# A change to a kernel

A Trainium2 kernel in raw Bass. Each change is traced through the code before it is run; then its result is given, and at the end why.

## The inputs

From the reference program:

~~~python
kernel_name = 'mk_macaron_d1_jaxref_r8_f661d2'
_drawn_inputs = setup_inputs
def setup_inputs(seed: int=0):
    np.random.seed(seed)
    _w = jnp.asarray
    def _L0_attn_setup():
        import jax, jax.numpy as jnp
        import numpy as np
        W_SEG = 256
        R = 4
        H = 16
        key = jax.random.key(seed)
        k0, k1, k2 = jax.random.split(key, 3)
        B, S, Hid = (2, 1024, 128)
        X = jax.random.normal(k0, (B, S, Hid), dtype=jnp.float32)
        Wq = jax.random.normal(k1, (Hid, Hid), dtype=jnp.float32) * 0.02
        bq = jnp.zeros((Hid,), jnp.float32)
        Wkv = jax.random.normal(k2, (Hid, 2 * Hid), dtype=jnp.float32) * 0.02
        bkv = jnp.zeros((2 * Hid,), jnp.float32)
        return {'X': X, 'Wq': Wq, 'bq': bq, 'Wkv': Wkv, 'bkv': bkv}
    _L0_attn_in = _L0_attn_setup()
    def _L0_ffn_setup():
        import jax, jax.numpy as jnp
        import numpy as np
        B, S, D, H, E = (4, 256, 128, 512, 8)
        key = jax.random.key(seed)
        ks = jax.random.split(key, 8)
        s_d = 1.0 / np.sqrt(D)
        s_h = 1.0 / np.sqrt(H)
        return {'x': jax.random.normal(ks[0], (B, S, D), dtype=jnp.float32), 'gate_w': jax.random.uniform(ks[1], (E, D), jnp.float32, -s_d, s_d), 'gate_b': jax.random.uniform(ks[2], (E,), jnp.float32, -s_d, s_d), 'w1': jax.random.uniform(ks[3], (E, H, D), jnp.float32, -s_d, s_d), 'b1': jax.random.uniform(ks[4], (E, H), jnp.float32, -s_d, s_d), 'w2': jax.random.uniform(ks[5], (E, D, H), jnp.float32, -s_h, s_h), 'b2': jax.random.uniform(ks[6], (E, D), jnp.float32, -s_h, s_h)}
    _L0_ffn_in = _L0_ffn_setup()
    _d = {'L0_attn_X': _L0_attn_in['X'], 'L0_attn_Wq': _L0_attn_in['Wq'], 'L0_attn_bq': _L0_attn_in['bq'], 'L0_attn_Wkv': _L0_attn_in['Wkv'], 'L0_attn_bkv': _L0_attn_in['bkv'], 'L0_ffn_gate_w': _L0_ffn_in['gate_w'], 'L0_ffn_gate_b': _L0_ffn_in['gate_b'], 'L0_ffn_w1': _L0_ffn_in['w1'], 'L0_ffn_b1': _L0_ffn_in['b1'], 'L0_ffn_w2': _L0_ffn_in['w2'], 'L0_ffn_b2': _L0_ffn_in['b2']}
    _x0 = _d['L0_attn_X']
    _d['L0_attn_X'] = jax.random.normal(jax.random.fold_in(jax.random.key(seed), 1), (32, 256, 128), dtype=_x0.dtype)
    del _x0
    return _d
def setup_inputs(seed=0):
    import zlib
    import numpy as np
    out = dict(_drawn_inputs(seed))
    spreads = {'L0_attn_bq': (0.0, 0.8), 'L0_attn_bkv': (0.0, 0.1)}
    factors = {'L0_attn_Wq': 8.0, 'L0_attn_Wkv': 2.919}
    for name, (base, spread) in spreads.items():
        noise = np.random.default_rng([zlib.crc32(name.encode()), seed]).standard_normal(out[name].shape)
        drawn = base * np.exp(spread * noise) if base else spread * noise
        out[name] = jnp.asarray(drawn.astype(out[name].dtype))
    for name, factor in factors.items():
        out[name] = (out[name] * factor).astype(out[name].dtype)
    return out
~~~

## The kernel

This version passes the check below. Parts that the changes do not touch are left out, as marked.

~~~python
from contextlib import ExitStack
import numpy as np
import concourse.bass as bass
from concourse import mybir
ALU = mybir.AluOpType
ACT = mybir.ActivationFunctionType
AX = mybir.AxisListType
ENGINE = mybir.EngineType
F32 = mybir.dt.float32
BF16 = mybir.dt.bfloat16
I32 = mybir.dt.int32
U32 = mybir.dt.uint32
P = 128
HEADS, HEAD_DIM, R = 16, 8, 4
CLASS_HEADS = HEADS // R
CLASS_CH = CLASS_HEADS * HEAD_DIM
ROWS = CLASS_HEADS // 2
PAIR = 2 * (HEAD_DIM + 1)
TOKENS_MAX = 8192
REGION = TOKENS_MAX // P + 1
SLOTS_MAX = 40
C_IDENT, C_TRI, C_IOTA, C_LOWER, C_HEAD, C_SLOT, C_REGION, C_EXPERT, C_END = (
    0, 128, 256, 264, 336, 340, 380, 388, 396)
def shape_constants(experts):
    c = np.zeros((P, C_END), np.float32)
    k = np.arange(P)
    c[:, C_IDENT:C_IDENT + P] = k[:, None] == k[None, :]
    c[:, C_TRI:C_TRI + P] = k[:, None] < k[None, :]
    e = np.arange(experts)
    c[:, C_IOTA:C_IOTA + experts] = e - experts
    c[:, C_LOWER:C_LOWER + (experts + 1) * experts] = (e[None, :] < np.arange(experts + 1)[:, None]).reshape(1, -1)
    c[:, C_HEAD:C_HEAD + CLASS_HEADS] = (k[:, None] % CLASS_CH) // HEAD_DIM == np.arange(CLASS_HEADS)[None, :]
    c[:, C_SLOT:C_SLOT + SLOTS_MAX] = np.arange(SLOTS_MAX)
    c[:, C_REGION:C_REGION + experts] = (1 + e * REGION) * P
    c[:, C_EXPERT:C_EXPERT + experts] = e
    return c
def macaron_kernel(nc, x, w_qkv, b_qkv, gate_w, gate_b, w1, b1, w2, b2, consts, out):
    TOKENS, D = x.shape
    E = gate_w.shape[1]
    HID = w1.shape[2]
    HC = HID // P
    CHUNKS = TOKENS // (P * R)
    TILES = TOKENS // P
    groups = {(0, 0): (0, 2), (0, 1): (2, 4), (0, 2): (6, 6), (0, 3): (12, 4),
              (1, 0): (0, 4), (1, 1): (4, 4), (1, 2): (8, 4), (1, 3): (12, 4)}
    phases = list(groups)
    phase_no = {k: i for i, k in enumerate(phases)}
    LAST = 3
    QUAD, QUADS = 4, 10
    RING = QUAD * QUADS
    WORK = TILES + E - 1
    SLOTS = -(-WORK // QUAD) * QUAD
    spans = {}
    for f in range(2):
        at = 0
        for g in range(1, LAST + 1):
            known = sum(groups[f, g]) * R
            end = WORK if g == LAST else (known - (E - 1)) // QUAD * QUAD
            spans[f, g] = (at, end)
            at = end
    list_no = {k: i for i, k in enumerate(spans)}
    def table_slots(k):
        return -(-spans[k][1] // QUAD) * QUAD - spans[k][0]
    W = D + 8
    C_MEAN, C_RSTD, C_TOKEN = D, D + 1, D + 7
    STATS = 6
    OUT_W = D + STATS
    NOBODY = 1 << 20
    PACK = HID + HC + D
    WEIGHT_SLOTS = 6
    AHEAD = 2
    DEEP = 4
    HIDDEN = 3
    SEQ = P // 2
    EPS = 1e-5
    SCALE = float(1.0 / np.sqrt(HEAD_DIM))
    QKV = 3 * CLASS_CH
    QKVG = QKV + E
    TG_MAX = max(chunks for _, chunks in groups.values()) * R
    sorted_rows = nc.dram_tensor("sorted_rows", ((1 + E * REGION) * P, W), F32, kind="Internal").ap()
    sorted_tiles = sorted_rows.rearrange("(n p) w -> n p w", p=P)
    x1 = nc.dram_tensor("x1", (TOKENS, OUT_W), F32, kind="Internal").ap()
    x_chunks = x.rearrange("(c p r) d -> p c r d", p=P, r=R)
    x1_chunks = x1.rearrange("(c p r) d -> p c r d", p=P, r=R)
    norms = {**{("ffn0", at): chunks for (f, _), (at, chunks) in groups.items() if f == 0},
             ("attn", 0): 3, ("attn", 3): CHUNKS - 3,
             **{("ffn1", at): chunks for (f, _), (at, chunks) in groups.items() if f == 1}}
    norm_no = {step: i for i, step in enumerate(norms)}
    TN_MAX = max(norms.values()) * R
    STEPS = range(-3, CHUNKS + 2)
    stream = [("ffn0", c) for c in range(CHUNKS)]
    for j in STEPS:
        stream += [("attn", j + 3)] * (j + 3 < CHUNKS)
    stream_no = {step: n for n, step in enumerate(stream)}
    def stream_bank(n):
        return n % 2 if stream[n][0] == "ffn0" else 0
    UNDER_WAY = 3
    pool_order = []
    for f in range(2):
        early = [("rows", (f, g), t) for g in range(LAST) for t in range(groups[f, g][1] * R)]
        final = [("rows", (f, LAST), t) for t in range(groups[f, LAST][1] * R)]
        outs = [("out", f, i) for i in range(WORK)]
        ahead = (0, 14)[f]
        pool_order += early + outs[:ahead] + final + outs[ahead:]
    pool_no = {item: q for q, item in enumerate(pool_order)}
    RANK_TILE = 12
    def number(f, i):
        return f * WORK + i
    def ring(f, i):
        return (f * SLOTS + i) % RING
    def quad_of(f, i):
        return (f * SLOTS + i) // QUAD % QUADS
    def quad_count(f, i):
        q = (f * SLOTS + i) // QUAD
        return sum(min(QUAD, WORK - (m * QUAD) % SLOTS) for m in range(q % QUADS, q + 1, QUADS))
    def ring_before(f, i):
        s = f * SLOTS + i + QUAD - 1 - RING
        if s < 0:
            return None
        return (s // SLOTS, min(s % SLOTS, WORK - 1))
    with ExitStack() as ctx:
        def sb(name, shape, dt=F32):
            return ctx.enter_context(nc.sbuf_tensor(name, shape, dt))
        def sem(name):
            return ctx.enter_context(nc.semaphore(name))
        bank = [ctx.enter_context(nc.psum_tensor(f"bank{i}", [P, 512], F32)) for i in range(2)]
        classes = ctx.enter_context(nc.psum_tensor("classes", [P, R, 512], F32))
        bank += [classes[:, r, :] for r in range(R)]
        bank += [ctx.enter_context(nc.psum_tensor(f"bank{i}", [P, 512], F32)) for i in range(6, 8)]
        cst = sb("cst", [P, C_END])
        ident = cst[:, C_IDENT:C_IDENT + P]
        expert_iota = cst[:, C_IOTA:C_IOTA + E]
        lower = cst[:, C_LOWER:C_LOWER + (E + 1) * E].rearrange("p (i e) -> p i e", e=E)
        head_mask = cst[:, C_HEAD:C_HEAD + CLASS_HEADS]
        slot_iota = cst[:, C_SLOT:C_SLOT + SLOTS_MAX]
        region_row = cst[:, C_REGION:C_REGION + E]
        expert_no = cst[:, C_EXPERT:C_EXPERT + E]
        tri = sb("tri", [P, P], BF16)
        ones = sb("ones", [P, P], BF16)
        average = sb("average", [P, P])
        eps = sb("eps", [P, 1])
        w_pack = sb("w_pack", [P, E, PACK])
        w2_sb = sb("w2_sb", [P, E, HC, D])
        gate_sb = sb("gate_sb", [P, E])
        gate_b_sb = sb("gate_b_sb", [P, E])
        wqkv_sb = sb("wqkv_sb", [P, R, QKV])
        bqkv_sb = sb("bqkv_sb", [P, R, QKV])
        gate_c = sb("gate_c", [P, E])
        gate_mean = sb("gate_mean", [P, E])
        wqkv_c = sb("wqkv_c", [P, R, QKVG])
        gate_rows = sb("gate_rows", [P, E])
        gate_by_class = sb("gate_by_class", [P, R, E])
        x_sb = sb("x_sb", [P, CHUNKS * R, W])
        token_no = x_sb[:].bitcast(I32)[:, :, C_TOKEN]
        filler = sb("filler", [P, W])
        filler_no = filler[:].bitcast(I32)[:, C_TOKEN:C_TOKEN + 1]
        stats_sb = sb("stats_sb", [P, CHUNKS * R, STATS])
        stats = {"ffn0": stats_sb[:], "attn": x_sb[:, :, D:D + STATS], "ffn1": stats_sb[:]}
        rstd_a = sb("rstd_a", [P, CHUNKS * R])
        mean = x_sb[:, :, C_MEAN]
        rstd = {"attn": rstd_a[:], "ffn0": x_sb[:, :, C_RSTD], "ffn1": x_sb[:, :, C_RSTD]}
        diff = sb("diff", [P, TN_MAX])
        square = sb("square", [P, TN_MAX])
        m2 = sb("m2", [P, TN_MAX])
        var = sb("var", [P, TN_MAX])
        std = sb("std", [P, TN_MAX])
        xc_T = sb("xc_T", [P, 2, R, P])
        raw = sb("raw", [P, TG_MAX, E])
        raw_x1 = sb("raw_x1", [P, CHUNKS * R, E])
        att_T = sb("att_T", [P, P])
        logits = sb("logits", [P, TG_MAX, E])
        top = sb("top", [P, TG_MAX])
        hit = sb("hit", [P, TG_MAX, E])
        first = sb("first", [P, TG_MAX])
        onehot = sb("onehot", [P, TG_MAX, E], BF16)
        place = sb("place", [P, TG_MAX, E])
        rows_f = sb("rows_f", [P, TG_MAX])
        rows = {k: sb(f"rows_{k[0]}{k[1]}", [P, groups[k][1] * R], U32) for k in phases}
        next_row = {k: sb(f"next_row_{k[0]}{k[1]}", [P, E]) for k in phases}
        next_tile = sb("next_tile", [P, E])
        ready_i = sb("ready_i", [P, E], I32)
        ready = sb("ready", [P, E])
        before_m = sb("before_m", [P, E + 1, E])
        before = sb("before", [P, E + 1])
        shift_by = sb("shift_by", [P, E])
        reached = sb("reached", [P, SLOTS_MAX, E + 1])
        chosen = sb("chosen", [P, SLOTS_MAX, E])
        tile_m = sb("tile_m", [P, SLOTS_MAX, E])
        expert_m = sb("expert_m", [P, SLOTS_MAX, E])
        tile_f = sb("tile_f", [P, SLOTS_MAX])
        expert_f = sb("expert_f", [P, SLOTS_MAX])
        used = sb("used", [P, E])
        tile_of = [sb(f"tile_of{f}", [P, SLOTS], I32) for f in range(2)]
        expert_of = [sb(f"expert_of{f}", [P, SLOTS], I32) for f in range(2)]
        pad_row = [sb(f"pad_row{f}", [P, E], I32) for f in range(2)]
        tile_rows = sb("tile_rows", [P, RING, W])
        tile_no = tile_rows[:].bitcast(U32)[:, :, C_TOKEN:C_TOKEN + 1]
        y_rows = sb("y_rows", [P, RING, OUT_W])
        stage_w = sb("stage_w", [P, WEIGHT_SLOTS, PACK])
        x_stage = sb("x_stage", [P, DEEP, D])
        xT = sb("xT", [P, DEEP, P])
        hT = sb("hT", [P, HIDDEN, HC, P])
        residual = sb("residual", [P, 3, D])
        V_SLOTS = 3
        qkv = sb("qkv", [P, R, QKV])
        qk = sb("qk", [P, 2, R, CLASS_CH])
        q_T = sb("q_T", [P, P])
        k_by_head = sb("k_by_head", [P, CLASS_HEADS, P])
        v_pairs = sb("v_pairs", [P, V_SLOTS, R, ROWS, 2, PAIR])
        row_max = sb("row_max", [P, R * CLASS_HEADS])
        probs = sb("probs", [P, 2, R, CLASS_HEADS * SEQ])
        probsT = sb("probsT", [P, R * ROWS, P])
        inv_sum = sb("inv_sum", [P, R * CLASS_HEADS])
        attended = sb("attended", [P, 2, R * CLASS_HEADS, HEAD_DIM])
        consts_loaded, weights_loaded = sem("consts_loaded"), sem("weights_loaded")
        x_loaded = [sem(f"x_loaded{c}") for c in range(CHUNKS)]
        pack_loaded, w2_loaded = sem("pack_loaded"), sem("w2_loaded")
        average_made, eps_made = sem("average_made"), sem("eps_made")
        means_done, centred = sem("means_done"), sem("centred")
        gate_rows_loaded, gate_ready = sem("gate_rows_loaded"), sem("gate_ready")
        att_T_done, att_T_copied = sem("att_T_done"), sem("att_T_copied")
        numbered = sem("numbered")
        fillers_made, fillers_stored = sem("fillers_made"), sem("fillers_stored")
        blocks_cleared = sem("blocks_cleared")
        v_done = sem("v_done")
        var_ready, std_ready, rstd_ready = sem("var_ready"), sem("std_ready"), sem("rstd_ready")
        xc_done, xc_copied = sem("xc_done"), sem("xc_copied")
        logits_done, logits_taken = sem("logits_done"), sem("logits_taken")
        onehot_ready, ranks_done = sem("onehot_ready"), sem("ranks_done")
        routed, tabled = sem("routed"), sem("tabled")
        landed = [sem(f"landed{s}") for s in range(UNDER_WAY)]
        pads_stored = sem("pads_stored")
        rows_loaded = [sem(f"rows_loaded{q}") for q in range(QUADS)]
        w_staged = [sem(f"w_staged{w}") for w in range(WEIGHT_SLOTS)]
        x_staged, xT_done, xT_copied = sem("x_staged"), sem("xT_done"), sem("xT_copied")
        h_done, relu_done = sem("h_done"), sem("relu_done")
        y_done, residual_ready, y_ready = sem("y_done"), sem("residual_ready"), sem("y_ready")
        y_summed = sem("y_summed")
        qkv_done, qkv_scaled, qk_ready, v_ready = sem("qkv_done"), sem("qkv_scaled"), sem("qk_ready"), sem("v_ready")
        qkT_done, q_ready, k_ready = sem("qkT_done"), sem("q_ready"), sem("k_ready")
        scores_done, shifted, exp_done = sem("scores_done"), sem("shifted"), sem("exp_done")
        probsT_done, probsT_copied = sem("probsT_done"), sem("probsT_copied")
        ctx_done, ctx_used, x2_ready = sem("ctx_done"), sem("ctx_used"), sem("x2_ready")
        block = ctx.enter_context(nc.Block())
        def logits_bank(k):
            return bank[2 + k[1] % 2] if k[0] == 0 else bank[3][:, 256:512]
        def ranks_of(k):
            n = (groups[k][1] * R + 1) * E
            if k[0] == 0:
                return bank[6 + k[1] % 2][:, 0:n]
            if k[1] == LAST:
                return bank[3][:, 0:n]
            return bank[4][:, 256:256 + n]
        def wait_landed(eng, q):
            for m in range(max(q - UNDER_WAY + 1, 0), q + 1):
                eng.wait_ge(landed[m % UNDER_WAY], 16 * (m // UNDER_WAY + 1))
        def load4(eng, which, table, i, top):
            _, values = nc.values_load_multi_w_load_instructions(
                table[0:1, i:i + QUAD], engines=(which,), min_val=0, max_val=top,
                skip_runtime_bounds_check_because="list_tiles makes them, within the tables for any routing")
            return values
        @block.sync
        def _(sp):
            for c in range(CHUNKS):
                sp.dma_start(x_sb[:, c * R:(c + 1) * R, 0:D], x_chunks[:, c]).then_inc(x_loaded[c], 16)
            sp.dma_start(w_pack[:, :, 0:HID], w1).then_inc(pack_loaded, 16)
            sp.dma_start(w_pack[:, :, HID:HID + HC], b1.rearrange("p (e c) -> p e c", c=HC)).then_inc(pack_loaded, 16)
            sp.dma_start(w_pack[:, :, HID + HC:PACK], b2.partition_broadcast(P)).then_inc(pack_loaded, 16)
            sp.dma_start(w2_sb[:], w2).then_inc(w2_loaded, 16)
            for r in range(R):
                for h in range(CLASS_HEADS):
                    row, channel = r * CLASS_CH + h * HEAD_DIM, (h * R + r) * HEAD_DIM
                    sp.dma_start(gate_rows[row:row + HEAD_DIM, :],
                                 gate_w[channel:channel + HEAD_DIM, :]).then_inc(gate_rows_loaded, 16)
            sp.wait_ge(fillers_made, 2)
            sp.dma_start(sorted_tiles[0], filler[:]).then_inc(fillers_stored, 16)
            sp.wait_ge(fillers_stored, 16)
            sp.wait_ge(pack_loaded, 48)
            def load_rows(f, i, n):
                before_these = ring_before(f, i)
                if before_these:
                    wait_landed(sp, pool_no["out", *before_these])
                at = load4(sp, ENGINE.SP, tile_of[f], i, E * REGION)
                for j in range(n):
                    s = ring(f, i + j)
                    sp.dma_start(tile_rows[:, s:s + 1, :],
                                 sorted_tiles[bass.ds(at[j], 1)].rearrange("n p w -> p n w")
                                 ).then_inc(rows_loaded[quad_of(f, i)], 16)
            def stage_weights(f, i, n):
                expert = load4(sp, ENGINE.SP, expert_of[f], i, E - 1)
                for j in range(n):
                    m = number(f, i + j)
                    if m >= WEIGHT_SLOTS:
                        freed = m - WEIGHT_SLOTS + 1
                        sp.wait_ge(h_done, freed)
                        sp.wait_ge(relu_done, freed)
                        sp.wait_ge(residual_ready, freed)
                    w = m % WEIGHT_SLOTS
                    sp.dma_start(stage_w[:, w:w + 1, :],
                                 w_pack[:, bass.ds(expert[j], 1), :]).then_inc(w_staged[w], 16)
            def store_pads(f):
                sp.wait_ge(tabled, list_no[f, LAST] + 1)
                for i in range(0, E, QUAD):
                    at = load4(sp, ENGINE.SP, pad_row[f], i, (1 + (E - 1) * REGION) * P + TOKENS)
                    for j in range(QUAD):
                        sp.dma_start(sorted_rows[bass.ds(at[j], P), :], filler[:]).then_inc(pads_stored, 16)
            for f in range(2):
# ... lines 308 to 324 left out
                if f == 0:
                    wait_landed(sp, pool_no["out", 0, WORK - 1])
                    for c in range(CHUNKS):
                        sp.dma_start(x_sb[:, c * R:(c + 1) * R, 0:OUT_W], x1_chunks[:, c]).then_inc(x_loaded[c], 16)
            wait_landed(sp, pool_no["out", 1, WORK - 1])
        @block.gpsimd
        def _(pool):
# ... lines 332 to 369 left out
        def _(act):
# ... lines 371 to 375 left out
            def deviation(step):
                act.wait_ge(var_ready, norm_no[step] + 1)
                n = norms[step] * R
                nc.scalar.activation(std[:, 0:n], var[:, 0:n], ACT.Sqrt, bias=eps[:]).then_inc(std_ready, 1)
            def copy_chunk(use, c):
                n = stream_no[use, c]
                act.wait_ge(xc_done, n + 1)
                nc.scalar.activation(xc_T[:, n % 2, :, :], bank[stream_bank(n)][:, :], ACT.Copy).then_inc(xc_copied, 1)
            def experts(f, chores):
                def relu(i):
                    n = number(f, i)
                    act.wait_ge(h_done, n + 1)
                    for c in range(HC):
                        last = nc.scalar.activation(hT[:, n % HIDDEN, c, :], bank[n % HIDDEN][:, c * P:(c + 1) * P],
                                                    ACT.Relu,
                                                    bias=stage_w[:, n % WEIGHT_SLOTS, HID + c:HID + c + 1])
                    last.then_inc(relu_done, 1)
                for i in range(WORK):
                    relu(i)
                    if i in chores:
                        chores[i]()
            def attention_step(j):
                if 0 <= j + 2 < CHUNKS:
                    n = j + 2
                    act.wait_ge(qkv_done, n + 1)
                    if n >= 1:
                        act.wait_ge(v_ready, n)
                    if ("attn", n) in norms:
                        act.wait_ge(rstd_ready, norm_no["attn", n] + 1)
                    for r in range(R):
                        i = n * R + r
                        nc.scalar.activation(qkv[:, r, :], bank[1][:, r * QKVG:r * QKVG + QKV], ACT.Copy,
                                             scale=rstd_a[:, i:i + 1])
                    nc.scalar.activation(raw_x1[:, n * R:(n + 1) * R, :],
                                         bank[1][:, 0:R * QKVG].rearrange("p (r n) -> p r n", r=R)[:, :, QKV:QKVG],
                                         ACT.Copy).then_inc(qkv_scaled, 1)
                if j + 3 < CHUNKS:
                    copy_chunk("attn", j + 3)
                if 0 <= j < CHUNKS:
                    for s in range(2):
                        act.wait_ge(probsT_done, 2 * j + s + 1)
                        nc.scalar.activation(probsT[:, 4 * s:4 * s + 4, :], bank[6 + s][:, :],
                                             ACT.Copy).then_inc(probsT_copied, 1)
                if 0 <= j + 2 < CHUNKS:
                    act.wait_ge(qkT_done, j + 3)
                    nc.scalar.activation(q_T[:], bank[1][:, 0:P], ACT.Copy).then_inc(q_ready, 1)
                    for h in range(CLASS_HEADS):
                        last = nc.scalar.activation(k_by_head[:, h, :], bank[1][:, P:2 * P], ACT.Copy,
                                                    scale=head_mask[:, h:h + 1])
                    last.then_inc(k_ready, 1)
                if 0 <= j - 1 < CHUNKS:
                    act.wait_ge(att_T_done, j)
                    nc.scalar.activation(att_T[:], bank[0][:, 0:P], ACT.Copy).then_inc(att_T_copied, 1)
                if 0 <= j + 1 < CHUNKS:
                    for s in range(2):
                        act.wait_ge(shifted, 2 * (j + 1) + s + 1)
                        part = probs[:, (j + 1) % 2, 2 * s:2 * s + 2, :]
                        nc.scalar.activation(part, part, ACT.Exp, scale=SCALE).then_inc(exp_done, 1)
# ... lines 434 to 454 left out
        def _(dve):
            count = [0]
            def done(ins):
                count[0] += 1
                return ins.then_inc(v_done, 1)
            def own():
                dve.wait_ge(v_done, count[0])
            dve.wait_ge(consts_loaded, 16)
            done(nc.vector.tensor_copy(tri[:], cst[:, C_TRI:C_TRI + P]))
            done(nc.vector.memset(ones[:], 1.0))
            def centre():
                dve.wait_ge(means_done, 1)
                nc.vector.tensor_tensor(gate_c[:], gate_sb[:], bank[4][:, 0:E], ALU.subtract).then_inc(centred, 1)
                done(nc.vector.tensor_copy(gate_mean[:], bank[4][:, 0:E]))
                nc.vector.tensor_tensor(wqkv_c[:, :, 0:QKV], wqkv_sb[:],
                                        bank[5][:, 0:R * QKV].rearrange("p (r n) -> p r n", r=R),
                                        ALU.subtract).then_inc(centred, 1)
                dve.wait_ge(centred, 2)
                nc.vector.tensor_copy(wqkv_c[:, :, QKV:QKVG],
                                      gate_c[:].unsqueeze(1).to_broadcast([P, R, E])).then_inc(centred, 1)
            def gate_for_attention():
                dve.wait_ge(blocks_cleared, 2)
                dve.wait_ge(gate_rows_loaded, 16 * R * CLASS_HEADS)
                own()
                for r in range(R):
                    s = slice(r * CLASS_CH, (r + 1) * CLASS_CH)
                    nc.vector.tensor_tensor(gate_by_class[s, r, :], gate_rows[s, :], gate_mean[s, :],
                                            ALU.subtract).then_inc(gate_ready, 1)
            def moments(use, c):
                for i in range(c * R, (c + 1) * R):
                    done(nc.vector.bn_stats(stats[use][:, i, :], x_sb[:, i, 0:D]))
# ... lines 486 to 505 left out
            def invert(step):
                use, at = step
                n = norms[step] * R
                dve.wait_ge(std_ready, norm_no[step] + 1)
                nc.vector.reciprocal(rstd[use][:, at * R:at * R + n], std[:, 0:n]).then_inc(rstd_ready, 1)
                dve.wait_ge(rstd_ready, norm_no[step] + 1)
            def per_expert(ap, w):
                return ap.unsqueeze(1).to_broadcast([P, w, ap.shape[1]])
            def per_token(ap, w=E):
                return ap.unsqueeze(2).to_broadcast([P, ap.shape[1], w])
            def logits_of(k):
                n = groups[k][1] * R
                return logits_bank(k)[:, 0:n * E].rearrange("p (t e) -> p t e", e=E)
            def take_logits(k):
                at, n = groups[k][0] * R, groups[k][1] * R
                dve.wait_ge(logits_done, sum(groups[k]) + k[0] * CHUNKS)
                own()
                done(nc.vector.tensor_tensor(raw[:, 0:n], logits_of(k), raw_x1[:, at:at + n, :], ALU.add))
                own()
                dve.sem_inc(logits_taken, 1)
            def pick(k, taken=False):
# ... lines 527 to 556 left out
                if phase_no[k]:
                    dve.wait_ge(ranks_done, phase_no[k])
                nc.vector.tensor_tensor(onehot[:, some], per_expert(expert_iota, n), per_token(first[:, some]),
                                        ALU.is_equal).then_inc(onehot_ready, 1)
                yield
            def place_rows(k):
# ... lines 563 to 571 left out
                own()
                done(nc.vector.tensor_tensor(place[:, t], place[:, t], onehot[:, t], ALU.mult))
                yield
                own()
# ... lines 576 to 635 left out
            def whole(steps):
                for _ in steps:
                    pass
            def experts(f, chores):
                def stage(i):
                    n, s = number(f, i), ring(f, i)
                    dve.wait_ge(rows_loaded[quad_of(f, i)], 16 * quad_count(f, i))
                    if n >= DEEP:
                        dve.wait_ge(xT_done, n + 1 - DEEP)
                    nc.vector.tensor_scalar(x_stage[:, n % DEEP, :], tile_rows[:, s, 0:D],
                                            tile_rows[:, s, C_MEAN:C_MEAN + 1], tile_rows[:, s, C_RSTD:C_RSTD + 1],
                                            ALU.subtract, ALU.mult).then_inc(x_staged, 1)
                def copy_xT(i):
                    n = number(f, i)
                    dve.wait_ge(xT_done, n + 1)
                    nc.vector.tensor_copy(xT[:, n % DEEP, :], bank[6 + n % 2][:, 0:P]).then_inc(xT_copied, 1)
                def add_residual(i):
                    n, s = number(f, i), ring(f, i)
                    w = n % WEIGHT_SLOTS
                    dve.wait_ge(w_staged[w], 16 * (n // WEIGHT_SLOTS + 1))
                    if n >= 3:
                        dve.wait_ge(y_summed, n - 2)
                    nc.vector.scalar_tensor_tensor(
                        out=residual[:, n % 3, :], in0=stage_w[:, w, HID + HC:PACK], scalar=0.5,
                        in1=tile_rows[:, s, 0:D], op0=ALU.mult, op1=ALU.add).then_inc(residual_ready, 1)
                def take_output(i):
                    n, s = number(f, i), ring(f, i)
                    dve.wait_ge(y_done, n + 1)
                    dve.wait_ge(residual_ready, n + 1)
                    nc.vector.scalar_tensor_tensor(
                        out=y_rows[:, s, 0:D], in0=bank[4 + n % 2][:, 0:D], scalar=0.5, in1=residual[:, n % 3, :],
                        op0=ALU.mult, op1=ALU.add).then_inc(y_summed, 1)
                def take_moments(i):
                    n, s = number(f, i), ring(f, i)
                    dve.wait_ge(y_summed, n + 1)
                    nc.vector.bn_stats(y_rows[:, s, D:OUT_W], y_rows[:, s, 0:D]).then_inc(y_ready, 1)
                for i in range(DEEP):
                    stage(i)
                for i in range(AHEAD):
                    copy_xT(i)
                for i in range(WORK + AHEAD):
                    if i + AHEAD < WORK:
                        copy_xT(i + AHEAD)
                    if i + DEEP < WORK:
                        stage(i + DEEP)
                    if i < WORK:
                        add_residual(i)
                    if i >= AHEAD:
                        take_output(i - AHEAD)
                    if f == 0 and i >= AHEAD + 1:
                        take_moments(i - AHEAD - 1)
                    for step in chores.get(i, ()):
                        next(step)
                if f == 0:
                    take_moments(WORK - 1)
            def attention_step(j):
                if 0 <= j - 1 < CHUNKS:
# ... lines 693 to 700 left out
                    nc.vector.tensor_tensor(mine, got[:, :, 0:HEAD_DIM],
                                            inv_sum[:].unsqueeze(2).to_broadcast([P, R * CLASS_HEADS, HEAD_DIM]),
                                            ALU.mult).then_inc(ctx_used, 1)
                    dve.wait_ge(ctx_used, n + 1)
                    chunk = x_sb[:, n * R:(n + 1) * R, :]
                    theirs = bass.AP(chunk.tensor, chunk.offset,
                                     [chunk.ap[0], [W + HEAD_DIM, R], [R * HEAD_DIM, CLASS_HEADS], [1, HEAD_DIM]])
                    nc.vector.tensor_tensor(theirs, theirs, mine.rearrange("p (r h) d -> p r h d", r=R),
# ... lines 709 to 721 left out
                def shift(s):
                    n = j + 1
                    sc = classes[:, 2 * s:2 * s + 2, 0:CLASS_HEADS * SEQ].rearrange("p r (h q) -> p r h q", q=SEQ)
                    m = row_max[:, 8 * s:8 * s + 8].rearrange("p (r h) -> p r h", r=2)
                    done(nc.vector.tensor_reduce(m, sc, AX.X, ALU.max))
                    own()
                    nc.vector.tensor_tensor(
                        probs[:, n % 2, 2 * s:2 * s + 2, :].rearrange("p r (h q) -> p r h q", q=SEQ), sc,
                        m.unsqueeze(3).to_broadcast([P, 2, CLASS_HEADS, SEQ]), ALU.subtract).then_inc(shifted, 1)
                if 0 <= j + 1 < CHUNKS:
                    shift(0)
                if 0 <= j + 2 < CHUNKS:
                    n = j + 2
                    dve.wait_ge(qkv_scaled, n + 1)
                    nc.vector.tensor_tensor(qk[:].rearrange("p s r n -> p r s n"),
                                            qkv[:, :, 0:2 * CLASS_CH].rearrange("p r (s n) -> p r s n", s=2),
                                            bqkv_sb[:, :, 0:2 * CLASS_CH].rearrange("p r (s n) -> p r s n", s=2),
                                            ALU.add).then_inc(qk_ready, 1)
                if 0 <= j + 1 < CHUNKS:
                    shift(1)
                if 0 <= j + 2 < CHUNKS:
                    n = j + 2
                    for b in range(2):
                        s = slice(b * SEQ, (b + 1) * SEQ)
                        for h in range(2):
                            col = h * (HEAD_DIM + 1)
                            def pair(ap):
                                return ap[s, :, 2 * CLASS_CH:].rearrange("p r (w h d) -> p r w h d", h=2,
                                                                         d=HEAD_DIM)[:, :, :, h, :]
                            last = nc.vector.tensor_tensor(
                                v_pairs[h * SEQ:(h + 1) * SEQ, n % V_SLOTS, :, :, b, col:col + HEAD_DIM],
                                pair(qkv), pair(bqkv_sb), ALU.add)
                    last.then_inc(v_ready, 1)
                if placing:
                    whole(placing)
            def first_moments(lo, hi):
                for c in range(lo, hi):
                    dve.wait_ge(x_loaded[c], 16)
                    moments("ffn0", c)
            dve.wait_ge(numbered, 2)
            centre()
            first_moments(0, 2)
            variance(("ffn0", 0))
            first_moments(2, 4)
            invert(("ffn0", 0))
            whole(pick((0, 0)))
            first_moments(4, 6)
            variance(("ffn0", 2))
            whole(place_rows((0, 0)))
            invert(("ffn0", 2))
            whole(pick((0, 1)))
            first_moments(6, 9)
            whole(place_rows((0, 1)))
            first_moments(9, 12)
            variance(("ffn0", 6))
            whole(list_tiles((0, 1)))
            invert(("ffn0", 6))
            whole(pick((0, 2)))
            first_moments(12, 14)
            whole(place_rows((0, 2)))
            first_moments(14, 16)
            variance(("ffn0", 12))
            whole(list_tiles((0, 2)))
            invert(("ffn0", 12))
            whole(pick((0, 3)))
            whole(place_rows((0, 3)))
            whole(list_tiles((0, 3)))
            experts(0, {})
            for c in range(3):
                dve.wait_ge(x_loaded[c], 32)
            variance(("attn", 0))
            invert(("attn", 0))
            gate_for_attention()
            dve.wait_ge(blocks_cleared, 2 + 2 * V_SLOTS)
            for j in STEPS:
                attention_step(j)
                if j == 0:
                    for c in range(3, CHUNKS):
                        dve.wait_ge(x_loaded[c], 32)
                    variance(("attn", 3))
                    invert(("attn", 3))
                for g in range(LAST):
                    at, chunks = groups[1, g]
                    seen = at + chunks
                    if j == seen:
                        variance(("ffn1", at))
                    if j == seen + 1:
                        invert(("ffn1", at))
                        whole(pick((1, g), True))
                    if j == seen + 3 and (1, g) in spans and g < LAST - 1:
                        whole(list_tiles((1, g)))
            last = (1, LAST)
            variance(("ffn1", groups[last][0]))
            take_logits(last)
            def inverted():
                invert(("ffn1", groups[last][0]))
                yield
            early = ([list_tiles((1, LAST - 1))] * 11 + [inverted()] + [pick(last, True)] * 7)
            late = [place_rows(last)] * 4 + [list_tiles(last)] * 11
            chores = {}
            for n, step in enumerate(early):
                chores.setdefault(1 + n // 2, []).append(step)
            for n, step in enumerate(late):
                chores.setdefault(RANK_TILE + 2 + n // 2, []).append(step)
            experts(1, chores)
        @block.tensor
        def _(pe):
            def transpose_chunk(use, c):
                n = stream_no[use, c]
                pe.wait_ge(x_loaded[c], 16 if use == "ffn0" else 32)
                depth = 2 if use == "ffn0" else 1
                if n >= depth:
                    pe.wait_ge(xc_copied, n + 1 - depth)
                if use == "attn" and c >= 5:
                    pe.wait_ge(att_T_copied, c - 4)
                for r in range(R):
                    last = nc.tensor.transpose(bank[stream_bank(n)][:, r * P:(r + 1) * P], x_sb[:, c * R + r, 0:D],
                                               ident)
                last.then_inc(xc_done, 1)
            def gate(c):
                n = stream_no["ffn0", c]
                k = next(k for k in phases if k[0] == 0 and groups[k][0] <= c < sum(groups[k]))
                pe.wait_ge(xc_copied, n + 1)
                for r in range(R):
                    t = (c - groups[k][0]) * R + r
                    last = nc.tensor.matmul(logits_bank(k)[:, t * E:(t + 1) * E], xc_T[:, n % 2, r, :], gate_c[:],
                                            start=True, stop=True)
                last.then_inc(logits_done, 1)
            def gate_attended(c):
                k = next(k for k in phases if k[0] == 1 and groups[k][0] <= c < sum(groups[k]))
                at = (c - groups[k][0]) * R * E
                if c == 0:
                    pe.wait_ge(gate_ready, R)
                pe.wait_ge(att_T_copied, c + 1)
                nc.tensor.matmul(logits_bank(k)[:, at:at + R * E], att_T[:],
                                 gate_by_class[:].rearrange("p r e -> p (r e)"), start=True,
                                 stop=True).then_inc(logits_done, 1)
            def rank(k):
                n = groups[k][1] * R
                at = ranks_of(k)
                pe.wait_ge(onehot_ready, phase_no[k] + 1)
                for t in range(n):
                    later = at[:, (t + 1) * E:(n + 1) * E].rearrange("p (t e) -> p t e", e=E)
                    last = nc.tensor.matmul(later, ones[:], onehot[:, t:t + 1, :].to_broadcast([P, n - t, E]),
                                            start=(t == 0), stop=(t == n - 1), skip_group_check=True)
                    if t == 0:
                        nc.tensor.matmul(at[:, 0:n * E], tri[:], onehot[:, 0:n].rearrange("p t e -> p (t e)"),
                                         start=False, stop=False, skip_group_check=True)
                last.then_inc(ranks_done, 1)
            def experts(f, chores):
                def transpose_x(i):
                    n = number(f, i)
                    pe.wait_ge(x_staged, n + 1)
                    if n >= 2:
                        pe.wait_ge(xT_copied, n - 1)
                    nc.tensor.transpose(bank[6 + n % 2][:, 0:P], x_stage[:, n % DEEP, :], ident).then_inc(xT_done, 1)
                def hidden(i):
                    n = number(f, i)
                    w = n % WEIGHT_SLOTS
                    pe.wait_ge(w_staged[w], 16 * (n // WEIGHT_SLOTS + 1))
                    pe.wait_ge(xT_copied, n + 1)
                    if n >= HIDDEN:
                        pe.wait_ge(relu_done, n + 1 - HIDDEN)
                    for c in range(HC):
                        last = nc.tensor.matmul(bank[n % HIDDEN][:, c * P:(c + 1) * P],
                                                stage_w[:, w, c * P:(c + 1) * P], xT[:, n % DEEP, :], start=True,
                                                stop=True)
                    last.then_inc(h_done, 1)
                def output(i):
                    n = number(f, i)
                    if n >= 2:
                        pe.wait_ge(y_summed, n - 1)
                    pe.wait_ge(relu_done, n + 1)
                    for c in range(HC):
                        last = nc.tensor.matmul(bank[4 + n % 2][:, 0:D], hT[:, n % HIDDEN, c, :],
                                                w2_sb[:, bass.ds(expert[i], 1), c, :], start=(c == 0), stop=(c == HC - 1))
                    last.then_inc(y_done, 1)
                listed = {spans[k][0]: list_no[k] for k in spans if k[0] == f}
                expert = {}
                def load_experts(i):
                    if i in listed:
                        pe.wait_ge(tabled, listed[i] + 1)
                    for j, value in enumerate(load4(pe, ENGINE.PE, expert_of[f], i, E - 1)):
                        expert[i + j] = value
                for i in range(AHEAD):
                    transpose_x(i)
                for i in range(WORK):
                    hidden(i)
                    if i + AHEAD < WORK:
                        transpose_x(i + AHEAD)
                    if i >= AHEAD:
                        output(i - AHEAD)
                    if i % QUAD == 0:
                        load_experts(i)
                    if i in chores:
                        chores[i]()
                for i in range(WORK - AHEAD, WORK):
                    output(i)
            def attention_step(j):
                if 0 <= j + 2 < CHUNKS:
                    n = j + 2
                    m = stream_no["attn", n]
                    pe.wait_ge(xc_copied, m + 1)
                    if n >= 1:
                        pe.wait_ge(q_ready, n)
                        pe.wait_ge(k_ready, n)
                    for r in range(R):
                        last = nc.tensor.matmul(bank[1][:, r * QKVG:(r + 1) * QKVG], xc_T[:, m % 2, r, :],
                                                wqkv_c[:, r, :], start=True, stop=True)
                    last.then_inc(qkv_done, 1)
                if 0 <= j - 2:
                    pe.wait_ge(shifted, 2 * min(j + 1, CHUNKS))
                    gate_attended(j - 2)
                for g in range(LAST):
                    if j == sum(groups[1, g]) + 3:
                        rank((1, g))
                if 0 <= j + 1 < CHUNKS:
                    n = j + 1
                    pe.wait_ge(q_ready, n + 1)
                    pe.wait_ge(k_ready, n + 1)
                    if n >= 1:
                        pe.wait_ge(shifted, 2 * n)
                    for r in range(R):
                        rows_r = slice(r * CLASS_CH, (r + 1) * CLASS_CH)
                        for b in range(2):
                            s = slice(b * SEQ, (b + 1) * SEQ)
                            last = nc.tensor.matmul(classes[s, r, 0:CLASS_HEADS * SEQ], q_T[rows_r, s],
                                                    k_by_head[rows_r, :, s], start=True, stop=True)
                    last.then_inc(scores_done, 1)
                if j + 3 < CHUNKS:
                    transpose_chunk("attn", j + 3)
                if 0 <= j < CHUNKS:
                    if j >= 1:
                        pe.wait_ge(ctx_used, j)
                    for s in range(2):
                        pe.wait_ge(exp_done, 2 * j + s + 1)
                        for u in range(4):
                            r, w = 2 * s + u // 2, u % 2
                            last = nc.tensor.transpose(bank[6 + s][:, u * P:(u + 1) * P],
                                                       probs[:, j % 2, r, w * P:(w + 1) * P], ident)
                        last.then_inc(probsT_done, 1)
                if 0 <= j - 1 < CHUNKS:
                    c = j - 1
                    pe.wait_ge(ctx_used, c + 1)
                    pe.wait_ge(xc_copied, CHUNKS + min(CHUNKS, j + 4))
                    if c >= 1:
                        pe.wait_ge(att_T_copied, c)
                    nc.tensor.transpose(bank[0][:, 0:P], attended[:, c % 2].rearrange("p h d -> p (h d)"),
                                        ident).then_inc(att_T_done, 1)
                if 0 <= j + 2 < CHUNKS:
                    pe.wait_ge(qk_ready, j + 3)
                    for s in range(2):
                        last = nc.tensor.transpose(bank[1][:, s * P:(s + 1) * P],
                                                   qk[:, s, :, :].rearrange("p r n -> p (r n)"), ident)
                    last.then_inc(qkT_done, 1)
                if 0 <= j < CHUNKS:
                    pe.wait_ge(v_ready, j + 1)
                    for s in range(2):
                        pe.wait_ge(probsT_copied, 2 * j + s + 1)
                        for u in range(4 * s, 4 * s + 4):
                            for b in range(2):
                                q = slice(b * SEQ, (b + 1) * SEQ)
                                last = nc.tensor.matmul(bank[6][q, u * PAIR:(u + 1) * PAIR], probsT[:, u, q],
                                                        v_pairs[:, j % V_SLOTS, u // ROWS, u % ROWS, b, :],
                                                        start=True, stop=True)
                    last.then_inc(ctx_done, 1)
            pe.wait_ge(consts_loaded, 16)
            pe.wait_ge(weights_loaded, 64)
            pe.wait_ge(average_made, 1)
            nc.tensor.matmul(bank[4][:, 0:E], average[:], gate_sb[:], start=True, stop=True)
            nc.tensor.matmul(bank[5][:, 0:R * QKV], average[:], wqkv_sb[:].rearrange("p r n -> p (r n)"), start=True,
                             stop=True).then_inc(means_done, 1)
            for c in range(CHUNKS + 1):
                if c < CHUNKS:
                    transpose_chunk("ffn0", c)
                if c == 1:
                    pe.wait_ge(centred, 1)
                if c >= 1:
                    gate(c - 1)
                if c == 5:
                    rank((0, 0))
                if c == 10:
                    rank((0, 1))
            rank((0, 2))
            rank((0, 3))
            pe.wait_ge(w2_loaded, 16)
            experts(0, {})
            pe.wait_ge(centred, 3)
            pe.wait_ge(blocks_cleared, 2 + 2 * V_SLOTS)
            for j in STEPS:
                attention_step(j)
            pe.wait_ge(logits_taken, phase_no[1, LAST] + 1)
            pe.wait_ge(routed, phase_no[1, LAST - 1] + 1)
            experts(1, {RANK_TILE: lambda: rank((1, LAST))})
def kernel(L0_attn_X, L0_attn_Wq, L0_attn_bq, L0_attn_Wkv, L0_attn_bkv, L0_ffn_gate_w, L0_ffn_gate_b,
           L0_ffn_w1, L0_ffn_b1, L0_ffn_w2, L0_ffn_b2):
    import concourse.bacc as bacc
    from concourse.bass_utils import run_bass_kernel_spmd
    shape = np.shape(L0_attn_X)
    d = shape[-1]
    e, hid, _ = np.shape(L0_ffn_w1)
    def by_class(w, parts):
        w = np.asarray(w).reshape(-1, parts, CLASS_HEADS, R, HEAD_DIM)
        return w.transpose(0, 3, 1, 2, 4).reshape(-1, R, parts * CLASS_CH)
    arrays = {
        "x": np.asarray(L0_attn_X).reshape(-1, d),
        "w_qkv": np.concatenate([by_class(L0_attn_Wq, 1), by_class(L0_attn_Wkv, 2)], axis=2),
        "b_qkv": np.concatenate([by_class(L0_attn_bq, 1), by_class(L0_attn_bkv, 2)], axis=2)[0],
        "gate_w": np.asarray(L0_ffn_gate_w).T,
        "gate_b": np.asarray(L0_ffn_gate_b),
        "w1": np.asarray(L0_ffn_w1).transpose(2, 0, 1),
        "b1": np.asarray(L0_ffn_b1).reshape(e * hid // P, P).T,
        "w2": np.asarray(L0_ffn_w2).reshape(e, d, hid // P, P).transpose(3, 0, 2, 1),
        "b2": np.asarray(L0_ffn_b2),
        "consts": shape_constants(e),
    }
    nc = bacc.Bacc("TRN2", target_bir_lowering=False, num_devices=1)
    maps, args = {}, []
    for name, a in arrays.items():
        a = np.ascontiguousarray(a)
        maps[f"in_{name}"] = a
        args.append(nc.dram_tensor(f"in_{name}", a.shape, mybir.dt.from_np(a.dtype), kind="ExternalInput").ap())
    args.append(nc.dram_tensor("out_x", arrays["x"].shape, F32, kind="ExternalOutput").ap())
    macaron_kernel(nc, *args)
    got = run_bass_kernel_spmd(nc, [maps], core_ids=[0])
    return got.results[0]["out_x"].reshape(shape)
~~~

## The check

Each version is built for the chip and then run in the instruction-level simulator with its race detector on. The run must end, and the outputs must be finite and agree with the reference within bounds. A version can fail by a data race, a semaphore race, a deadlock, NaN or inf, wrong values, a read of memory that it has not written, or a refusal by the build. The simulator fills memory that was never written with NaN and refuses most reads of bytes that still belong to an earlier tile.

## Change 1, to the kernel above

~~~diff
--- before.py
+++ after.py
@@ -103,6 +103,7 @@
         ahead = (0, 14)[f]
         pool_order += early + outs[:ahead] + final + outs[ahead:]
     pool_no = {item: q for q, item in enumerate(pool_order)}
+    START_WARMERS, WARMERS = 40, 3
     RANK_TILE = 12
     def number(f, i):
         return f * WORK + i
@@ -917,6 +918,10 @@
                         chores[i]()
                 for i in range(WORK - AHEAD, WORK):
                     output(i)
+            def keep_busy(n):
+                for _ in range(n):
+                    nc.tensor.matmul(bank[7][:, 0:512], ones[:], onehot[:, 0:1, :].to_broadcast([P, 512 // E, E]),
+                                     start=True, stop=True, skip_group_check=True)
             def attention_step(j):
                 if 0 <= j + 2 < CHUNKS:
                     n = j + 2
@@ -968,6 +973,9 @@
                         pe.wait_ge(att_T_copied, c)
                     nc.tensor.transpose(bank[0][:, 0:P], attended[:, c % 2].rearrange("p h d -> p (h d)"),
                                         ident).then_inc(att_T_done, 1)
+                if 0 <= j < CHUNKS:
+                    pe.wait_ge(probsT_copied, 2 * j + 2)
+                    keep_busy(WARMERS)
                 if 0 <= j + 2 < CHUNKS:
                     pe.wait_ge(qk_ready, j + 3)
                     for s in range(2):
@@ -1006,6 +1014,8 @@
             rank((0, 3))
             pe.wait_ge(w2_loaded, 16)
             experts(0, {})
+            pe.wait_ge(xT_copied, WORK)
+            keep_busy(START_WARMERS)
             pe.wait_ge(centred, 3)
             pe.wait_ge(blocks_cleared, 2 + 2 * V_SLOTS)
             for j in STEPS:
~~~

### Trace

1. Hunk by hunk.
 - Hunk 1 adds the numbers `START_WARMERS, WARMERS = 40, 3`.
 - Hunk 2 adds `keep_busy(n)`: PE matmuls that write `bank[7][:, 0:512]` and read `ones` and `onehot[:, 0:1, :]`, with no increment.
 - Hunk 3 adds, in PE `attention_step(j)` for 0 <= j < CHUNKS, a wait `probsT_copied >= 2*j+2` and three warmers, between the `att_T` transpose and the `qk` transposes.
 - Hunk 4 adds, after `experts(0, {})`, a wait `xT_copied >= WORK` and forty warmers.

2. Is the new matmul legal? E = 8, so `512 // E` = 64 and 64*8 = 512 columns of fp32, 2048 bytes, exactly one bank. Both operands are BF16 in SBUF. A flat output with a 3-D moving operand already occurs in `classes[s, r, 0:CLASS_HEADS * SEQ]` against `k_by_head[rows_r, :, s]`. The operands are well formed.

3. Bank 7 at the start. TILES = 64 and WORK = 71. Odd items are transposed into `bank[7]` and read by `copy_xT`, whose increments reach n+1 = 71 on the last one. The wait for 71 therefore follows every such read. Ranks (0,1) and (0,3) also used bank 7, but `whole(place_rows((0, 3)))` precedes DVE's `experts(0, {})`. No reader of bank 7 remains.

4. Bank 7 in the steps. At j=0 the transposes for s=1 fill it, ACT copies it, and `probsT_copied` reaches 2. At j=7 the count is 16, at j=15 it is 32. The wait covers exactly those copies. The context matmuls use `bank[6]`, columns 0 to 143. The next transposes into bank 7 are PE writes, and the Trainium skill's TensorE page says matmuls complete in program order. Bank 7 closes, including its clearing of accumulate bits, since nothing accumulates there.

5. Can the new wait deadlock? At step j ACT copies probsT before it waits for `qkT_done` j+3. Its earlier needs are `qkv_done` and `xc_done`, issued by PE before the warmers. The copies need `probsT_done`, also earlier. No cycle appears.

6. Who writes `onehot`? In `pick`, DVE writes `onehot[:, some]` after `dve.wait_ge(ranks_done, phase_no[k])`. That wait protects the reads of earlier `rank` calls; warmers increment nothing. The forty start warmers precede later PE increments that DVE needs, such as `scores_done`, so they finish before any attention-phase pick.

7. Do the step warmers meet a write? Groups (1,0), (1,1), (1,2) have `seen` = 4, 8, 12, so DVE runs `whole(pick((1, g), True))` after its steps 5, 9 and 13. Take 5. PE step 5 issues qkv matmul (`qkv_done` 8), `gate_attended(3)` (`logits_done` 20), scores for chunk 6 (`scores_done` 7), chunk 8's transposes, the probs transposes (`probsT_done` 12), the att transpose (`att_T_done` 5), then warmers, then `qkT_done` 8.

8. What holds DVE back before that pick? Its step 5 uses chunk 4's context, finished in PE step 4; the shifts use scores of chunk 6, and `qkv_scaled` 8 follows `qkv_done` 8. Logits 20 also come ahead of the warmers. `ranks_done >= 4` was reached before the attention phase. None of these printed facts comes after the step 5 warmers.

9. Could PE be ordered the other way, after the write? Before the warmers PE waits for `ctx_used` 5, made at the front of DVE step 5, and for `probsT_copied` 12, whose chain goes back to `shifted` 12 in DVE step 4. Both precede the pick. The step 6 warmers do follow it, because `ctx_used` 6 is made in DVE step 6; only the step 5 ones are loose.

10. One remaining path is `invert(("ffn1", 0))`, which waits for `std_ready`. ACT's `deviation` calls for this phase are in left-out lines. If ACT made it after its step 5, which waits for `qkT_done` 8, the warmers would be ordered. Its input `var_ready` is available after DVE step 4, so a call after ACT step 4 gives no such order. Parts of `attention_step` and `pick` are also left out, so this cannot be fully settled.

11. Other reads: `ones` is set once and never rewritten. The last phase's pick runs in `experts(1, chores)`, after `ctx_done` 16, which follows the j=15 warmers. These close.

12. Weighing: bank 7 and progress are sound. The exposed access is the PE read of `onehot[:, 0:1, :]` in steps 5, 9 and 13 against DVE's `is_equal` write, ordered by no printed semaphore. The forecast is a data race on `onehot`, with the unseen `deviation` placement the only visible escape.

Verdict before the run: it fails with a data race (chance of passing: 17 in 100).

### Result

The version failed with a data race.

~~~text
RaceCondition: Single-core race (core 0)
WRITE(onehot) without proper synchronization with prior op READ(onehot) which is PE instruction #1170, but this WRITE is only synchronized with PE instructions through #1154.
Prior Instruction I-11973 :  PE Matmult out=[dt.float32@bank7_set:[[512, 128], [1, 512]]] in=[dt.bfloat16@onehot_set:[[192, 128], [0, 64], [1, 8]], dt.bfloat16@ones_set:[[128, 128], [1, 128]]] start_tensor_calc=True stop_tensor_calc=True tile_size=(128, 128) tile_position=(0, 0) 
Current Instruction I-7002 : DVE TensorTensor wait:S[ranks_done]>=4 out=[dt.bfloat16@onehot_set:[[192, 128], [1, 128]]] in=[dt.float32@cst_set+256:[[396, 128], [0, 16], [1, 8]], dt.float32@first_set:[[24, 128], [1, 16], [0, 8]]] op=AluOpType.is_equal  update:S[onehot_ready]++1
~~~

## Trying a fix

Step 12 found this: `ranks_done>=4` marks write I-7002 as the pick of (1, 0), synchronized through PE #1154, short of warmer read #1170. The warmers need a moving operand nobody rewrites; `ones` supplies it for every caller without another wait.

~~~diff
--- before.py
+++ after.py
@@ -921,5 +921,6 @@
             def keep_busy(n):
                 for _ in range(n):
-                    nc.tensor.matmul(bank[7][:, 0:512], ones[:], onehot[:, 0:1, :].to_broadcast([P, 512 // E, E]),
+                    nc.tensor.matmul(bank[7][:, 0:512], ones[:],
+                                     ones[:, 0:E].unsqueeze(1).to_broadcast([P, 512 // E, E]),
                                      start=True, stop=True, skip_group_check=True)
             def attention_step(j):
~~~

No warmer reads `onehot` any more, so I-7002 has no such read to meet. `ones` is written once, before the first `onehot_ready` that `rank` waits for. The moving shape stays 64 by 8 BF16, and no storage or count changes. The remaining risk is a fault on bank 7 that the first message hid, but its readers are covered by `xT_copied` 71 and `probsT_copied` 2*j+2. Passing is very likely. Chance of passing: 93 in 100.

The patched version passed the check.

The run confirms that reading `ones` removes the race and that nothing it hid fails the check; the patched version was not run on a chip. The patch cures the conflict without added order. Both calls of `keep_busy`, their counts and their waits stay, so no part of the change is given up. The two added waits were not tested alone.

## Why change 1 failed

The deciding rule comes from the message: a write must be synchronised with the earlier read of the same bytes. In the passing kernel the only printed PE readers of `onehot` are in `rank`, and `last.then_inc(ranks_done, 1)` with `dve.wait_ge(ranks_done, phase_no[k])` protects them. The warmers added a reader that increments nothing, and that wait counts only the ranks.

On a chip (not run) the overlap is real, but by the printed code only the checker objects. The warmer's result in bank 7 is read by nothing, each use starts with a transpose that overwrites it, and the read does not alter `onehot`.

The trace in hindsight. Steps 7 to 9 decided it and hold: they name the step 5 warmers, the pick after DVE step 5 and the absence of an ordering semaphore. Step 10 left the unseen `deviation` call open; the message settles that for (1, 0), since the write was synchronised only through #1154. The pairs at steps 9 and 13 follow the same pattern and were not reported. Step 11 cites `ctx_done` 16, whose DVE wait is in left-out lines, but the printed `logits_done` 32 wait in `take_logits(last)` also orders it. The trace did not ask whether the racing value is ever used. Step 5 lists ACT's earlier needs too narrowly: before the `probsT` copies ACT also waits for `v_ready`, and at n = 3 for `rstd_ready`. By the printed lines `v_ready` comes from the DVE step before. The `deviation` call behind `rstd_ready` is left out, so for that wait the pass of the patched version, which keeps the same waits, shows that nothing deadlocks. The bank 7 and progress steps fit the patched version's pass.

To carry over. When filler work is added that signals nothing, check every operand it reads for later writers and what orders them after the read. Prefer an operand that is never rewritten, even if the result is discarded.
